# A change to a kernel

A Trainium2 kernel in raw Bass. Each change is traced through the code before it is run; then its result is given, and at the end why.

## The inputs

The reference program's inputs, by name, type and shape:

~~~text
x: float32 [6250, 96]
src: int32 [206250]
dst: int32 [206250]
edge_attr_96: float32 [206250, 96]
L0_gnn_W_self1: float32 [96, 96]
L0_gnn_W_neigh1: float32 [96, 96]
L0_gnn_W_pool: float32 [96, 96]
L0_gnn_b_pool: float32 [96]
L0_gnn_W_self2: float32 [96, 96]
L0_gnn_W_neigh2: float32 [96, 96]
L0_gnn_g1: float32 [96]
L0_gnn_beta1: float32 [96]
L0_gnn_g2: float32 [96]
L0_gnn_beta2: float32 [96]
L1_gnn_Wq: float32 [96, 96]
L1_gnn_bq: float32 [96]
L1_gnn_Wk: float32 [96, 96]
L1_gnn_bk: float32 [96]
L1_gnn_We: float32 [96, 96]
L1_gnn_be: float32 [96]
L1_gnn_Wv: float32 [96, 96]
L1_gnn_bv: float32 [96]
~~~

## The kernel

This version passes the check below. Parts that the changes do not touch are left out, as marked.

~~~python
import concourse.bass as bass
from concourse import mybir
from contextlib import ExitStack
F32 = mybir.dt.float32
BF16 = mybir.dt.bfloat16
I32 = mybir.dt.int32
ALU = mybir.AluOpType
ACT = mybir.ActivationFunctionType
AX = mybir.AxisListType
N, D, E = 6250, 96, 206250
H = 8
HD = D // H
P = 128
J = 4
GE = P * J
FULL = E // GE
TAIL = E - FULL * GE
R = 4
TURNS = -(-(FULL + 1) // R)
NG = TURNS * R
W = 64
NT = -(-N // P)
NFULL = N // P
NTAIL = N - NFULL * P
NP = NT * P
K7 = 7
KC = K7 * P
NK = NT // K7
NCH = 14
CH = NP // NCH
LAST = N - (NCH - 1) * CH
TRANS = 3
XTURNS = 1 + -(-NT // (TRANS * R))
HALVES = ((0, 4), (4, K7))
DSUM = D + 1
DMSG = D + H
PAD_DST = -1
EC = 125
NEC = E // EC
EPS = 1e-5
AHEAD = 4
def build(nc, x, src, dst, src_m, src_t, dst_m, dst_t, prv_m, prv_t, nxt_m, nxt_t, edge_attr, Ws1, Wn1, Wp, bp, Ws2, Wn2,
          g1, be1, g2, be2, Wq, bq, Wk, bk, We, be, Wv, bv, out):
    ctx = ExitStack()
    with ctx:
        def sb(name, shape, dt=F32):
            return ctx.enter_context(nc.sbuf_tensor(name, shape, dt))
        def sem(name):
            return ctx.enter_context(nc.semaphore(name))
        counts_row = nc.dram_tensor("counts_row", (NP,), F32, kind="Internal").ap()
        kv_table = nc.dram_tensor("kv_table", (NP, 2 * D), F32, kind="Internal").ap()
        xN = sb("xN", [P, NT, D])
        stage = sb("stage", [P, NT, 2 * D])
        xT = sb("xT", [DSUM, NP])
        acc = sb("acc", [P, 2, NP])
# ... lines 56 to 65 left out
        S = sb("S", [P, R, 2 * J, W])
# ... lines 67 to 110 left out
        hn = prod[:, :, :].rearrange("p b c -> p (b c)")[:, 0:K7 * D].rearrange("p (k c) -> p k c", k=K7)
# ... lines 112 to 118 left out
        kT, qT, vT = flat[0:D, 0:NP], acc[0:D, 1, :], xT[0:D, :]
        kq = prod[0:D, 0, 0:EC]
        msgs = msg[0:DMSG, :, :, :].rearrange("p b j c -> p (b j c)")
        vE, weight, weighted = msgs[:, 0:EC], msgs[:, EC:2 * EC], msgs[:, 2 * EC:3 * EC]
        same_head = kvg[0:D, 0, :, :].rearrange("p j c -> p (j c)")[:, 0:DMSG]
        bank = [ctx.enter_context(nc.psum_tensor(f"bank{k}", [P, 512], F32)) for k in range(8)]
        s_x, s_w, s_wp, s_wb, s_gb = sem("s_x"), sem("s_w"), sem("s_wp"), sem("s_wb"), sem("s_gb")
        s_src, s_dst, s_prv, s_nxt = sem("s_src"), sem("s_dst"), sem("s_prv"), sem("s_nxt")
        s_kvtab, s_out = sem("s_kvtab"), sem("s_out")
        s_gat = [sem(f"s_gat{r}") for r in range(R)]
        s_kvg = [sem(f"s_kvg{r}") for r in range(R)]
        s_ea = [sem(f"s_ea{r}") for r in range(R)]
        s_tail = sem("s_tail")
        s_zero, s_pads, s_iden = sem("s_zero"), sem("s_pads"), sem("s_iden")
        s_v = sem("s_v")
        s_base, s_baseP, s_rel = sem("s_base"), sem("s_baseP"), sem("s_rel")
        s_ones = sem("s_ones")
        s_idx, s_free0, s_S, s_xe, s_xec, s_hpT = (sem("s_idx"), sem("s_free0"), sem("s_S"), sem("s_xe"),
                                                   sem("s_xec"), sem("s_hpT"))
# ... lines 138 to 142 left out
        s_stat, s_u, s_z, s_hN, s_lst, s_mv, s_sd, s_rs, s_nb, s_x1 = (
            sem("s_stat"), sem("s_u"), sem("s_z"), sem("s_hN"), sem("s_lst"), sem("s_mv"), sem("s_sd"), sem("s_rs"),
            sem("s_nb"), sem("s_x1"))
        s_h, s_row = sem("s_h"), sem("s_row")
        s_x1T, s_x1c, s_kv, s_kvD, s_kvA = sem("s_x1T"), sem("s_x1c"), sem("s_kv"), sem("s_kvD"), sem("s_kvA")
# ... lines 148 to 161 left out
        s_wv, s_nz, s_hn, s_add, s_lst2, s_mv2, s_sd2, s_rs2, s_nb2, s_fin = (
            sem("s_wv"), sem("s_nz"), sem("s_hn"), sem("s_add"), sem("s_lst2"), sem("s_mv2"), sem("s_sd2"),
            sem("s_rs2"), sem("s_nb2"), sem("s_fin"))
        def ready(i, r):
            return i * R + (r + 1 + AHEAD)
        def freed(i, r, depth):
            return i * R + (r + 1 + AHEAD - depth)
        def landed(i, r, per_turn):
            return (i + r // R) * per_turn + per_turn
        def wait_past(eng, s, value):
            if not (isinstance(value, int) and value <= 0):
                eng.wait_ge(s, value)
        def pipeline(eng, turn, lag, turns=TURNS, per=R, peel=0, between=lambda: None):
            peel = max(peel, -(-lag // per))
            for p in range(peel):
                turn(p, range(per), lambda r: p * per + r >= 0)
                if p == 0:
                    between()
            with eng.Fori(peel, turns) as i:
                turn(i, range(per), lambda r: True)
            turn(turns, range(lag), lambda r: r < 0)
        def own_tiles(i, r):
            g = (i - 1) * R + r if isinstance(i, int) else NT
            return range(0) if g < 0 else range(min(g * TRANS, NT), min((g + 1) * TRANS, NT))
        def irregular(eng):
            eng.wait_ge(s_flag_c, 1)
            flag = eng.value_load(flag_i[0:1, 0:1], min_val=0, max_val=2 * E)
            return eng.If(flag > 0)
        block = ctx.enter_context(nc.Block())
        @block.sync
        def _(sp):
            def edges(to, main, tail, done):
                n = tail.shape[0]
                sp.dma_start(to[:, 0:FULL * J], main).then_inc(done, 16)
                sp.dma_start(to[0:n // J, FULL * J:(FULL + 1) * J],
                             tail[0:n // J * J].rearrange("(p j) -> p j", j=J)).then_inc(done, 16)
                sp.dma_start(to[n // J:n // J + 1, FULL * J:FULL * J + n % J],
                             tail[n // J * J:n].rearrange("(a j) -> a j", a=1)).then_inc(done, 16)
# ... lines 200 to 202 left out
            edges(dst_i, dst_m, dst_t, s_dst)
            sp.dma_start(w_pool[0:D, :], Wp[:, :]).then_inc(s_wp, 16)
            sp.dma_start(w_pool[D:DSUM, :], bp.rearrange("(a c) -> a c", a=1)).then_inc(s_wp, 16)
            sp.wait_ge(s_pads, 3)
            edges(prv_i, prv_m, prv_t, s_prv)
            sp.wait_ge(s_pads, 4)
            edges(nxt_i, nxt_m, nxt_t, s_nxt)
            sp.wait_ge(s_zero, 1)
            sp.wait_ge(s_rel, 1)
            sp.dma_start(xN[:, 0:NFULL, :], x[0:NFULL * P, :].rearrange("(t p) c -> p t c", p=P)).then_inc(s_x, 16)
            sp.dma_start(xN[0:NTAIL, NFULL, :], x[NFULL * P:N, :]).then_inc(s_x, 16)
            for w, v in ((w_self1, Ws1), (w_neigh1, Wn1), (w_self2, Ws2), (w_neigh2, Wn2)):
                sp.dma_start(w[:, :], v[:, :]).then_inc(s_w, 16)
            for w, v, b in ((w_kv[:, 0:D], Wk, bk), (w_kv[:, D:2 * D], Wv, bv),
                            (w_q[:, :], Wq, bq), (w_e[:, :], We, be)):
                sp.dma_start(w[0:D, :], v[:, :]).then_inc(s_wb, 16)
                sp.dma_start(w[D:D + 1, :], b.rearrange("(a c) -> a c", a=1)).then_inc(s_wb, 16)
            with nc.allow_non_contiguous_dma(reason="four columns of 96 numbers"):
                for n, v in enumerate((g1, be1, g2, be2)):
                    sp.dma_start(gb[:, n:n + 1], v.rearrange("(c a) -> c a", a=1)).then_inc(s_gb, 16)
            def load_ends(c, done):
                for n, a in enumerate((src, dst)):
                    sp.dma_start(ends_i[:, n, :], a[bass.ds(c * EC, EC)].rearrange("(a c) -> a c", a=1)
                                 ).then_inc(done, 16)
# ... lines 227 to 230 left out
            sp.wait_ge(s_deg, 1)
            sp.dma_start(counts, acc[D:DSUM, 0, :].rearrange("a (p t) -> a p t", t=NT)).then_inc(s_row, 16)
            sp.wait_ge(s_deg, 2)
            sp.dma_start(counts_row.rearrange("(p t) -> p t", t=NT), counts).then_inc(s_row, 16)
            sp.wait_ge(s_row, 32)
            sp.dma_start(countsB, counts_row.rearrange("(a n) -> a n", a=1).to_broadcast([D, NP])
                         ).then_inc(s_row, 16)
            def store_table(i, k0, k1):
                sp.dma_start(kv_table[bass.ds(i * KC + k0 * P, (k1 - k0) * P), :].rearrange("(t p) c -> p t c", p=P),
                             stage[:, bass.ds(i * K7 + k0, k1 - k0), :]).then_inc(s_kvtab, 16)
            with sp.Fori(0, NK - 1) as i:
                sp.wait_ge(s_kvD, i * 2 + 2)
                sp.wait_ge(s_kvA, i * 2 + 2)
                store_table(i, 0, K7)
            for n, (k0, k1) in enumerate(HALVES):
# ... lines 246 to 249 left out
            def load_group(i, r, ea_src):
                sp.wait_ge(s_T, freed(i, r, R))
                ea_src()
# ... lines 253 to 278 left out
            def store(i, tiles):
                sp.wait_ge(s_fin, i * K7 + K7)
                sp.dma_start(out[bass.ds(i * KC, tiles * P), :].rearrange("(t p) c -> p t c", p=P),
                             xN[:, bass.ds(i * K7, tiles), :]).then_inc(s_out, 16)
# ... lines 283 to 302 left out
                def gather(i, r):
                    pool.wait_ge(s_i, ready(i, r))
                    pool.sem_inc(s_tick, 1)
                    pool.wait_ge(s_free, freed(i, r, R))
                    pool.sem_inc(s_tick, 1)
                    some = 1 if isinstance(i, int) and i * R + r > FULL else J
                    for j in range(some):
                        pool.indirect_dma_start(
                            out=to[:, r, j, :], out_offset=None, in_=table,
                            in_offset=bass.IndirectOffsetOnAxis(ap=idx[:, r, j:j + 1], axis=0)
                        ).then_inc(s_done[r], 16 * J // some)
# ... lines 314 to 329 left out
            def last_residual():
                k0, k1 = HALVES[1]
                with pool.Fori(0, NK) as i:
                    own = bass.ds(i * K7 + k0, k1 - k0)
                    pool.wait_ge(s_hn, i * 2 + 2)
                    pool.sem_inc(s_tick, 1)
                    pool.tensor_tensor(xN[:, own, :], xN[:, own, :], hn[:, k0:k1, :], ALU.add).then_inc(s_add, 1)
# ... lines 337 to 350 left out
        def copy_indices(act, i, r, s_done, s_i):
            act.wait_ge(s_done[r % R], landed(i, r, 16 * J))
            act.copy(idx[:, r % R, :], src_all[:, bass.ds((i * R + (r + R)) * J, J)]).then_inc(s_i, 1)
        @block.scalar
        def _(act):
# ... lines 356 to 364 left out
                def front_copy(r):
                    copy_indices(act, i, r, s_gat, s_idx)
                    act.wait_ge(s_xe, ready(i, r))
                    act.wait_ge(s_scan, freed(i, r, 2))
                    act.copy(xeC[0:D, r % 2, :], bank[0][0:D, :])
                    act.copy(keepC[:, r % 2, :], bank[1][0:D, :]).then_inc(s_xec, 1)
                def back_copy(r):
                    act.wait_ge(s_back, ready(i, r))
                    act.wait_ge(s_max, freed(i, r, 2))
                    act.copy(scanE[:, r % 2, :, :],
                             bank[4 + r % 2][:, 0:J * D].rearrange("p (j c) -> p j c", j=J)).then_inc(s_bcp, 1)
# ... lines 376 to 380 left out
            def zero_half():
                act.wait_ge(s_bad, 1)
                act.copy(acc[:, 1, NP // 2:NP], eps_col[:, 1:2].to_broadcast([P, NP - NP // 2])).then_inc(s_free0, 1)
            pipeline(act, turn1, 2, between=zero_half)
            def linear(m, first):
                def chunk(i, steps, live):
                    for r in steps:
                        c = i * 2 + r
                        act.wait_ge(s_lin, c + (first + 1))
                        act.copy(acc[0:D, m, bass.ds(c * CH, CH)], bank[r % 2][0:D, 0:CH]).then_inc(s_linc, 1)
                return chunk
            pipeline(act, linear(1, 0), 0, NCH // 2, 2)
# ... lines 393 to 396 left out
            def nodes(i, steps, live):
                def branch2(t):
                    o2 = acc[0:D, 1, bass.ds(t * KC, KC)]
                    act.activation(o2, o2, ACT.Identity, bias=shs[:, :], scale=ga[:, 1:2]).then_inc(s_u, 1)
                def transposed(t):
                    act.wait_ge(s_x1T, t + 1)
                    for h, (k0, k1) in enumerate(HALVES):
                        last = act.copy(xT[0:D, bass.ds(t * KC + k0 * P, (k1 - k0) * P)],
                                        bank[2 + h][0:D, 0:(k1 - k0) * P])
                    last.then_inc(s_x1c, 1)
                def copies(t):
                    for n, tiles in ((1, 2), (3, 1)):
                        act.wait_ge(s_kv, t * 4 + (n + 1))
                        act.copy(stage[:, bass.ds(t * K7 + 2 * n, tiles), :].rearrange("p a c -> p (a c)"),
                                 bank[4 + n][:, 0:tiles * 2 * D]).then_inc(s_kvA, 1)
                def normalize(t):
                    act.wait_ge(s_mv, t + 1)
                    act.activation(lnr[:, :], lnmv[:, :, 1:2].rearrange("p t a -> p (t a)"), ACT.Sqrt,
                                   bias=eps_col[:, 0:1]).then_inc(s_sd, 1)
                    act.wait_ge(s_nb, t + 1)
                    for k in range(K7):
                        last = act.activation(xN[:, bass.ds(t * K7 + k, 1), :].rearrange("p a c -> p (a c)"),
                                              bank[k // 4][:, (k % 4) * D:(k % 4 + 1) * D], ACT.Identity,
                                              bias=lnb[:, k:k + 1], scale=lnr[:, k:k + 1])
                    last.then_inc(s_x1, 1)
                for r in steps:
                    if live(r - 3):
                        transposed(i + (r - 3))
                    if live(r - 2):
                        normalize(i + (r - 2))
                    if live(r - 3):
                        copies(i + (r - 3))
                    if live(r):
                        branch2(i + r)
            pipeline(act, nodes, 3, NK, 1)
            act.copy(idx[:, :, :].rearrange("p r j -> p (r j)"), src_all[:, 0:R * J]).then_inc(s_idx2, R + AHEAD)
            def turn2(i, steps, live):
                def window(r):
                    base = act.value_load(base_i[0:1, bass.ds(i * R + r, 1)], min_val=0, max_val=N - W)
                    act.wait_ge(s_q, freed(i, r, 2))
                    act.copy(xwin[:, r % 2, :], xT[:, bass.ds(base, W)]).then_inc(s_xw, 1)
                def T_copy(r):
                    act.wait_ge(s_T, ready(i, r))
                    act.wait_ge(s_EQ, freed(i, r, 2))
                    act.copy(eaC[0:D, r % 2, :], bank[0][0:D, :])
                    act.copy(stC[:, r % 2, :], bank[1][0:W, :]).then_inc(s_tc, 1)
                def exp(r):
                    act.wait_ge(s_clip, ready(i, r))
                    act.wait_ge(s_agg, freed(i, r, 2))
                    act.activation(msg[:, r % 2, :, D:DMSG], sc[:, r % 2, :].rearrange("p (j h) -> p j h", j=J),
                                   ACT.Exp).then_inc(s_exp, 1)
                for r in steps:
                    if live(r):
                        window(r)
                        T_copy(r)
                    if live(r - 2):
                        copy_indices(act, i, r - 2, s_kvg, s_idx2)
                        exp(r - 2)
            pipeline(act, turn2, 2)
            with irregular(act):
                with act.Fori(0, NEC) as c:
# ... lines 458 to 460 left out
                    act.activation(weight, weight, ACT.Exp).then_inc(s_w2, 1)
            def last_norm(i, steps, live):
                if live(-1):
                    t0 = i - 1
                    act.wait_ge(s_nb2, t0 + 1)
                    for k in range(K7):
                        t = t0 * K7 + k
                        row = xN[:, bass.ds(t, 1), :].rearrange("p a c -> p (a c)")
                        act.activation(row, row, ACT.Identity, bias=lnb[:, k:k + 1],
                                       scale=lnr[:, k:k + 1]).then_inc(s_fin, 1)
                if live(0):
                    wait_past(act, s_fin, i * K7)
                    act.wait_ge(s_mv2, i + 1)
                    act.activation(lnr[:, :],
                                   lnmv[:, :, 1:2].rearrange("p t a -> p (t a)"), ACT.Sqrt,
                                   bias=eps_col[:, 0:1]).then_inc(s_sd2, 1)
            pipeline(act, last_norm, 1, NK, 1)
        @block.vector
        def _(dve):
            steps = [0]
            def step(ins):
                steps[0] += 1
                ins.then_inc(s_v, 1)
                dve.wait_ge(s_v, steps[0])
# ... lines 485 to 514 left out
            def one_hot(i, r, cols, s_used, s_made):
                dve.wait_ge(s_used, freed(i, r, R))
                dve.tensor_tensor(S[:, r % R, 0:cols * J, :], iotaW[:, :].unsqueeze(1).to_broadcast([P, cols * J, W]),
                                  rel[:, bass.ds(i * R + r, 1), 0:cols, :].rearrange("p a b j -> p (a b j)")
                                  .unsqueeze(2).to_broadcast([P, cols * J, W]),
                                  ALU.is_equal).then_inc(s_made, 1)
# ... lines 521 to 525 left out
                def running_max(r):
                    dve.wait_ge(s_hpT, ready(i, r))
                    dve.wait_ge(s_back, freed(i, r, 2))
                    dve.wait_ge(s_scan, freed(i, r, 1))
                    dve.tensor_tensor_scan(out=scan[:, r % 2, :], data0=keepC[:, r % 2, :],
                                           data1=bank[2 + r % 2][0:D, :],
                                           initial=scan[:, (r + 1) % 2, GE - 1:GE], op0=ALU.mult,
                                           op1=ALU.max).then_inc(s_scan, 1)
                def add_window(r, rows, m, s_part, s_own):
                    base = dve.value_load(base_i[0:1, bass.ds(i * R + r, 1)], min_val=0, max_val=N - W)
                    dve.wait_ge(s_part, ready(i, r))
                    dve.wait_ge(s_own, freed(i, r, 1))
                    a = acc[0:rows, m, bass.ds(base, W)]
                    dve.tensor_tensor(a, a, bank[6 + m][0:rows, 0:W], ALU.add).then_inc(s_own, 1)
                def features(i, r):
                    tiles = own_tiles(i, r)
                    if len(tiles):
                        dve.wait_ge(s_sum, ready(i, r))
                        dve.tensor_copy(xT[0:D, tiles[0] * P:(tiles[-1] + 1) * P], bank[6][0:D, W:W + len(tiles) * P])
# ... lines 545 to 554 left out
            def find_irregular():
                step(dve.scalar_tensor_tensor(out=spare, in0=before, scalar=0.0, in1=tmpE[:, :, :], op0=ALU.add,
                                              op1=ALU.is_gt, accum_out=bad[:, 0:1]))
                step(dve.tensor_scalar(spare, rel[:, :, 0, :], float(W - 1), 0.0, ALU.is_gt, ALU.add,
                                       accum_out=bad[:, 1:2]))
                dve.tensor_tensor(bad[:, 0:1], bad[:, 0:1], bad[:, 1:2], ALU.add).then_inc(s_bad, 1)
                dve.memset(acc[:, 1, 0:NP // 2], 0.0).then_inc(s_free0, 1)
                dve.wait_ge(s_free0, 3)
# ... lines 563 to 623 left out
            step(dve.tensor_tensor(sh[:, :], gv[:, :, 1], sh[:, :], ALU.subtract))
            dve.tensor_tensor(shs[:, :], sh[:, 0:1], sh[:, 1:2], ALU.add).then_inc(s_z, 1)
            def layer_norm_stats(i, source, s_st, s_m):
                dve.sem_inc(s_tick, 1)
                for k in range(K7):
                    dve.bn_stats(lnst[:, k, :], source(k)).then_inc(s_st, 1)
                dve.wait_ge(s_st, i * K7 + K7)
                dve.sem_inc(s_tick, 1)
                for k in range(K7):
                    last = dve.bn_aggr(lnmv[:, k, :], lnst[:, k, :])
                last.then_inc(s_m, 1)
            def layer_norm_scale(i, s_s, s_r, s_n):
                dve.wait_ge(s_s, i + 1)
                dve.reciprocal(lnr[:, :], lnr[:, :]).then_inc(s_r, 1)
                dve.wait_ge(s_r, i + 1)
                dve.scalar_tensor_tensor(out=lnb[:, :], in0=lnmv[:, :, 0:1].rearrange("p t a -> p (t a)"),
                                         scalar=-1.0, in1=lnr[:, :], op0=ALU.mult, op1=ALU.mult).then_inc(s_n, 1)
            def nodes(i, steps, live):
                def leaky(t):
                    o1, o2 = acc[0:D, 0, bass.ds(t * KC, KC)], acc[0:D, 1, bass.ds(t * KC, KC)]
                    dve.wait_ge(s_u, t + 1)
                    dve.scalar_tensor_tensor(out=o1, in0=o1, scalar=ga[:, 0:1], in1=o2, op0=ALU.mult,
                                             op1=ALU.add).then_inc(s_z, 1)
                    dve.wait_ge(s_z, t * 2 + 2)
                    dve.scalar_tensor_tensor(out=o2, in0=o1, scalar=0.01, in1=o1, op0=ALU.mult,
                                             op1=ALU.max).then_inc(s_z, 1)
                def copies(t):
                    for n in (0, 2):
                        dve.wait_ge(s_kv, t * 4 + (n + 1))
                        dve.tensor_copy(stage[:, bass.ds(t * K7 + 2 * n, 2), :].rearrange("p a c -> p (a c)"),
                                        bank[4 + n][:, 0:4 * D]).then_inc(s_kvD, 1)
                for r in steps:
                    if live(r):
                        leaky(i + r)
                    if live(r - 1):
                        dve.wait_ge(s_hN, i + (r - 1) + 1)
                        layer_norm_stats(i + (r - 1), lambda k: bank[k // 4][:, (k % 4) * D:(k % 4 + 1) * D],
                                         s_lst, s_mv)
                    if live(r - 1):
                        layer_norm_scale(i + (r - 1), s_sd, s_rs, s_nb)
                    if live(r - 2):
                        copies(i + (r - 2))
            pipeline(dve, nodes, 2, NK, 1)
            dve.wait_ge(s_free0, 4)
            def general_attention(dve):
                dve.wait_ge(s_kvtab, 16 * (NK + 1))
                with dve.Fori(0, NCH) as c:
                    at = bass.ds(c * CH, CH)
                    dve.wait_ge(s_kqv, c + 1)
                    for n, to in enumerate((kT, qT, vT)):
                        last = dve.tensor_copy(to[:, at], bank[n][0:D, 0:CH])
                    last.then_inc(s_kqvc, 1)
                dve.wait_ge(s_kqvc, NCH)
                dve.memset(msgs[D:DMSG, 0:EC], 1.0)
                dve.sem_inc(s_used2, 1)
                dve.memset(acc[0:DMSG, 0, :], 0.0).then_inc(s_edge2, 1)
                dve.wait_ge(s_edge2, 1)
                with dve.Fori(0, NEC) as c:
                    dve.wait_ge(s_ends2, c * 48 + 48)
                    dve.sem_inc(s_tick, 1)
                    with dve.Fori(0, EC) as e:
                        a, b = (dve.value_load(ends_i[0:1, n, bass.ds(e, 1)], min_val=0, max_val=N - 1)
                                for n in range(2))
                        dve.tensor_tensor(kq[:, bass.ds(e, 1)], kT[:, bass.ds(a, 1)], qT[:, bass.ds(b, 1)],
                                          ALU.mult).then_inc(s_kq, 1)
                        dve.tensor_copy(vE[0:D, bass.ds(e, 1)], vT[:, bass.ds(a, 1)]).then_inc(s_kq, 1)
                    dve.wait_ge(s_kq, (c + 1) * (2 * EC))
                    dve.wait_ge(s_eE, c + 1)
                    dve.tensor_tensor(kq, kq, bank[1][0:D, 0:EC], ALU.mult).then_inc(s_kqe, 1)
                    dve.wait_ge(s_dot, c + 1)
                    dve.tensor_scalar(weight, bank[2][0:DMSG, 0:EC], 5.0, -5.0, ALU.min, ALU.max
                                      ).then_inc(s_dotc, 1)
                    dve.wait_ge(s_w2, c + 1)
                    dve.tensor_tensor(weighted, vE, weight, ALU.mult).then_inc(s_wd, 1)
                    dve.wait_ge(s_wd, c + 1)
                    dve.sem_inc(s_tick, 1)
                    with dve.Fori(0, EC) as e:
                        b = dve.value_load(ends_i[0:1, 1, bass.ds(e, 1)], min_val=0, max_val=N - 1)
                        dve.wait_ge(s_edge2, c * EC + e + 1)
                        dve.sem_inc(s_tick, 1)
                        to = acc[0:DMSG, 0, bass.ds(b, 1)]
                        dve.tensor_tensor(to, to, weighted[:, bass.ds(e, 1)], ALU.add).then_inc(s_edge2, 1)
                    dve.sem_inc(s_used2, 1)
                dve.wait_ge(s_edge2, E + 1)
                dve.sem_inc(s_made1, 1)
            def turn2(i, steps, live):
                def products_e(r):
                    b = r % 2
                    dve.wait_ge(s_kvg[r % R], landed(i, r, 16 * J))
                    dve.wait_ge(s_EQ, ready(i, r))
                    dve.wait_ge(s_p3, freed(i, r, 2))
                    dve.tensor_tensor(prod[:, b, :].rearrange("p (j c) -> p j c", j=J), kvg[:, r % R, :, 0:D],
                                      bank[2 + b][:, 0:J * D].rearrange("p (j c) -> p j c", j=J),
                                      ALU.mult).then_inc(s_p1, 1)
                def products_q(r):
                    b = r % 2
                    dve.wait_ge(s_p1, ready(i, r))
                    dve.tensor_tensor(prod[:, b, :], prod[:, b, :], bank[4 + b][:, 0:J * D],
                                      ALU.mult).then_inc(s_p2, 1)
                def head_sums(r):
                    b = r % 2
                    dve.wait_ge(s_p2, ready(i, r))
                    dve.wait_ge(s_exp, freed(i, r, 2))
                    dve.reduce_sum(sc[:, b, :], prod[:, b, :].rearrange("p (h d) -> p h d", d=HD),
                                   AX.X).then_inc(s_p3, 1)
                def queries(r):
                    dve.wait_ge(s_q, ready(i, r))
                    dve.wait_ge(s_agg, freed(i, r, 3))
                    dve.wait_ge(s_EQ, freed(i, r, 2))
                    dve.tensor_copy(qwin[:, r % 2, :], bank[6 + (r + 1) % 2][0:W, W:W + D]).then_inc(s_qc, 1)
                def clip(r):
                    b = r % 2
                    dve.wait_ge(s_p3, ready(i, r))
                    dve.tensor_scalar(sc[:, b, :], sc[:, b, :], 5.0, -5.0, ALU.min, ALU.max).then_inc(s_clip, 1)
                def message(r):
                    b = r % 2
                    dve.wait_ge(s_exp, ready(i, r))
                    dve.tensor_tensor(msg[:, b, :, 0:D].rearrange("p j (h d) -> p j h d", d=HD),
                                      kvg[:, r % R, :, D:2 * D].rearrange("p j (h d) -> p j h d", d=HD),
                                      msg[:, b, :, D:DMSG].unsqueeze(3).to_broadcast([P, J, H, HD]),
                                      ALU.mult).then_inc(s_msg, 1)
                def add_window(r):
                    base = dve.value_load(base_i[0:1, bass.ds(i * R + r, 1)], min_val=0, max_val=N - W)
                    dve.wait_ge(s_agg, ready(i, r))
                    dve.wait_ge(s_acc2, freed(i, r, 1))
                    a = acc[0:DMSG, 0, bass.ds(base, W)]
                    dve.tensor_tensor(a, a, bank[6 + r % 2][0:DMSG, 0:W], ALU.add).then_inc(s_acc2, 1)
                for r in steps:
                    if live(r - 2):
                        products_e(r - 2)
                    if live(r):
                        one_hot(i, r, 1, s_agg, s_S2)
                    if live(r - 2):
                        products_q(r - 2)
                    if live(r - 3):
                        message(r - 3)
                    if live(r - 2):
                        head_sums(r - 2)
                    if live(r - 4):
                        add_window(r - 4)
                    if live(r - 2):
                        clip(r - 2)
                    if live(r):
                        queries(r)
            pipeline(dve, turn2, 4)
            with irregular(dve):
                general_attention(dve)
            def last_norm(i, steps, live):
                if live(0):
                    dve.wait_ge(s_wv, i + 1)
                    wait_past(dve, s_hn, i * 2)
                    parts = []
                    for h, (k0, k1) in enumerate(HALVES):
                        rows = bank[h][:, 0:(k1 - k0) * DMSG]
                        parts.append((k0, k1, rows.rearrange("p (k c) -> p k c", c=DMSG)))
                    for k0, k1, rows in parts:
                        last = dve.tensor_scalar_add(nz[:, k0:k1, :], rows[:, :, D:DMSG], 1e-6)
                    last.then_inc(s_nz, 1)
                    dve.wait_ge(s_nz, i * 2 + 1)
                    dve.reciprocal(nz[:, :, :], nz[:, :, :]).then_inc(s_nz, 1)
                    dve.wait_ge(s_nz, i * 2 + 2)
                    wait_past(dve, s_add, i * 2)
                    for k0, k1, rows in parts:
                        dve.tensor_tensor(hn[:, k0:k1, :].rearrange("p k (h d) -> p k h d", d=HD),
                                          rows[:, :, 0:D].rearrange("p k (h d) -> p k h d", d=HD),
                                          nz[:, k0:k1, :].unsqueeze(3).to_broadcast([P, k1 - k0, H, HD]),
                                          ALU.mult).then_inc(s_hn, 1)
                    k0, k1 = HALVES[0]
                    own = bass.ds(i * K7, k1)
                    dve.wait_ge(s_hn, i * 2 + 1)
                    dve.tensor_tensor(xN[:, own, :], xN[:, own, :], hn[:, k0:k1, :], ALU.add).then_inc(s_add, 1)
                if live(-1):
                    layer_norm_scale(i - 1, s_sd2, s_rs2, s_nb2)
                if live(0):
                    dve.wait_ge(s_add, i * 2 + 2)
                    wait_past(dve, s_mv2, i)
                    layer_norm_stats(i, lambda k: xN[:, bass.ds(i * K7 + k, 1), :].rearrange("p a c -> p (a c)"),
                                     s_lst2, s_mv2)
            pipeline(dve, last_norm, 1, NK, 1)
        @block.tensor
        def _(pe):
            for s in (s_xe, s_hpT, s_sum, s_back, s_max, s_T, s_q, s_EQ, s_agg):
                pe.sem_inc(s, AHEAD)
            pe.wait_ge(s_iden, 6)
            pe.wait_ge(s_base, 1)
            pe.matmul(bank[7][:, 0:NG], first_row[:, :], tmpE[:, :, 0], start=True, stop=True).then_inc(s_baseP, 1)
            pe.wait_ge(s_wp, 32)
            pe.wait_ge(s_rel, 1)
            def turn1(i, steps, live):
                def front(r):
                    pe.wait_ge(s_gat[r], landed(i, r, 16 * J))
                    pe.wait_ge(s_xec, freed(i, r, 1))
                    for j in range(J):
                        pe.transpose(bank[0][0:D, j:GE:J], xg[:, r, j, 0:D], ident[:, :])
                    for j in range(J):
                        last = pe.matmul(bank[1][0:D, j:GE:J],
                                         keep[:, bass.ds(i * R + r, 1), j].to_broadcast([P, D]), identb[:, :],
                                         start=True, stop=True)
                    last.then_inc(s_xe, 1)
                def pool_layer(r):
                    b = r % 2
                    pe.wait_ge(s_xec, ready(i, r))
                    pe.wait_ge(s_scan, freed(i, r, 2))
                    pe.matmul(bank[2 + b][0:D, :], w_pool[:, :], xeC[:, b, :], start=True,
                              stop=True).then_inc(s_hpT, 1)
                def sums(r):
                    pe.wait_ge(s_S, ready(i, r))
                    pe.wait_ge(s_acc, freed(i, r, 1))
                    for n, t in enumerate(own_tiles(i, r)):
                        pe.transpose(bank[6][0:D, W + n * P:W + (n + 1) * P], xN[:, t, :], ident[:, :])
                    for j in range(J):
                        last = pe.matmul(bank[6][0:DSUM, 0:W], xg[:, r, j, :], S[:, r % R, j, :],
                                         start=j == 0, stop=j == J - 1)
                    last.then_inc(s_sum, 1)
                def back(r):
                    b = r % 2
                    pe.wait_ge(s_scan, ready(i, r))
                    pe.wait_ge(s_bcp, freed(i, r, 2))
                    for j in range(J):
                        last = pe.transpose(bank[4 + b][:, j * D:(j + 1) * D], scan[:, b, j:GE:J], ident[0:D, 0:D])
                    last.then_inc(s_back, 1)
                def ends(r):
                    b = r % 2
                    pe.wait_ge(s_bcp, ready(i, r))
                    pe.wait_ge(s_accm, freed(i, r, 1))
                    for j in range(J):
                        last = pe.matmul(bank[7][0:D, 0:W], scanE[:, b, j, :], S[:, r % R, J + j, :],
                                         start=j == 0, stop=j == J - 1)
                    last.then_inc(s_max, 1)
# ... lines 853 to 857 left out
                    if live(r - 3):
                        ends(r - 3)
                    if live(r):
                        sums(r)
                    if live(r - 2):
                        back(r - 2)
            pipeline(pe, turn1, 3, peel=XTURNS, between=lambda: pe.wait_ge(s_x, 32))
            pe.wait_ge(s_acc, NG + AHEAD)
            pe.wait_ge(s_accm, NG + AHEAD)
            pe.wait_ge(s_bad, 1)
            pe.matmul(bank[7][0:1, 0:1], bad[:, 0:1], ones_col[:, :], start=True, stop=True).then_inc(s_flag, 1)
            with irregular(pe):
                with pe.Fori(0, NCH) as c:
                    pe.matmul(bank[0][0:D, 0:CH], w_pool[:, :], xT[:, bass.ds(c * CH, CH)], start=True,
                              stop=True).then_inc(s_hp, 1)
                    pe.wait_ge(s_hpc, c + 1)
                pe.wait_ge(s_made0, 1)
            pe.wait_ge(s_w, 64)
            def linear(m, first, ws, wn):
                def chunk(i, steps, live):
                    for r in steps:
                        c = i * 2 + r
                        at = bass.ds(c * CH, CH)
                        if m == 0:
                            pe.wait_ge(s_mean, c + 1)
                        wait_past(pe, s_linc, c + (first - 1))
                        o = bank[r % 2][0:D, 0:CH]
                        pe.matmul(o, ws[:, :], xT[0:D, at], start=True, stop=False)
                        pe.matmul(o, wn[:, :], acc[0:D, m, at], start=False, stop=True).then_inc(s_lin, 1)
                return chunk
            pipeline(pe, linear(1, 0, w_self2, w_neigh2), 0, NCH // 2, 2, peel=1)
            pipeline(pe, linear(0, NCH, w_self1, w_neigh1), 0, NCH // 2, 2)
            for i in range(NK + 2):
                if 1 <= i <= NK:
                    pe.wait_ge(s_h, i)
                    wait_past(pe, s_x1, i - 1)
                    for k in range(K7):
                        at = ((i - 1) * K7 + k) * P
                        last = pe.transpose(bank[k // 4][:, (k % 4) * D:(k % 4 + 1) * D], acc[0:D, 0, at:at + P],
                                            ident[0:D, 0:D])
                    last.then_inc(s_hN, 1)
                t = i - 2
                if t >= 0:
                    pe.wait_ge(s_x1, t + 1)
                    wait_past(pe, s_x1c, t)
                    for k in range(K7):
                        last = pe.transpose(bank[2 + k // 4][0:D, (k % 4) * P:(k % 4 + 1) * P],
                                            xN[:, t * K7 + k, :], ident[:, :])
                    last.then_inc(s_x1T, 1)
                    pe.wait_ge(s_x1c, t + 1)
                    for n in range(4):
                        if t > 0:
                            pe.wait_ge(s_kvA if n % 2 else s_kvD, (t - 1) * 2 + n // 2 + 1)
                        for k in range(2 * n, min(2 * n + 2, K7)):
                            last = pe.matmul(bank[4 + n][:, (k % 2) * 2 * D:(k % 2 + 1) * 2 * D],
                                             xT[:, (t * K7 + k) * P:(t * K7 + k + 1) * P], w_kv[:, :],
                                             start=True, stop=True)
                        last.then_inc(s_kv, 1)
            pe.wait_ge(s_kvA, 2 * NK)
            pe.wait_ge(s_kvD, 2 * NK)
            def turn2(i, steps, live):
                def transposes(r):
                    b = r % 2
                    pe.wait_ge(s_ea[r], i * 16 + 16)
                    pe.wait_ge(s_tc, freed(i, r, 1))
                    pe.wait_ge(s_S2, ready(i, r))
                    for j in range(J):
                        pe.transpose(bank[0][0:D, j * P:(j + 1) * P], ea[:, r, j, :], ident[:, :])
                    for j in range(J):
                        last = pe.transpose(bank[1][0:W, j * P:(j + 1) * P], S[:, r % R, j, :], ident[:, :])
                    last.then_inc(s_T, 1)
                def expand(r):
                    b = r % 2
                    pe.wait_ge(s_tc, ready(i, r))
                    pe.wait_ge(s_qc, ready(i, r))
                    pe.wait_ge(s_p2, freed(i, r, 2))
                    for j in range(J):
                        pe.matmul(bank[2 + b][:, j * D:(j + 1) * D], eaC[:, b, j * P:(j + 1) * P], w_e[:, :],
                                  start=True, stop=True)
                    for j in range(J):
                        last = pe.matmul(bank[4 + b][:, j * D:(j + 1) * D], stC[:, b, j * P:(j + 1) * P],
                                         qwin[:, b, :], start=True, stop=True)
                    last.then_inc(s_EQ, 1)
                def queries(r):
                    pe.wait_ge(s_xw, ready(i, r))
                    wait_past(pe, s_acc2, freed(i, r, 5))
                    pe.wait_ge(s_qc, freed(i, r, 2))
                    pe.matmul(bank[6 + (r + 1) % 2][0:W, W:W + D], xwin[:, r % 2, :], w_q[:, :], start=True,
                              stop=True).then_inc(s_q, 1)
                def aggregate(r):
                    b = r % 2
                    pe.wait_ge(s_msg, ready(i, r))
                    pe.wait_ge(s_acc2, freed(i, r, 2))
                    for j in range(J):
                        last = pe.matmul(bank[6 + b][0:DMSG, 0:W], msg[:, b, j, :], S[:, r % R, j, :],
                                         start=j == 0, stop=j == J - 1)
                    last.then_inc(s_agg, 1)
                for r in steps:
                    if live(r - 1):
                        expand(r - 1)
                    if live(r):
                        transposes(r)
                        queries(r)
                    if live(r - 3):
                        aggregate(r - 3)
            pipeline(pe, turn2, 3)
            pe.wait_ge(s_acc2, NG + AHEAD)
            with irregular(pe):
# ... lines 966 to 972 left out
                with pe.Fori(0, NEC) as c:
                    pe.wait_ge(s_ends2, c * 48 + 48)
                    pe.transpose(bank[0][0:D, 0:EC], ea[0:EC, 0, 0, :], ident[0:EC, 0:EC]).then_inc(s_eaT, 1)
                    pe.wait_ge(s_eaTc, c + 1)
                    pe.matmul(bank[1][0:D, 0:EC], w_e[:, :], eaC[:, 0, 0:EC], start=True, stop=True).then_inc(s_eE, 1)
                    pe.wait_ge(s_kqe, c + 1)
                    pe.matmul(bank[2][0:DMSG, 0:EC], same_head, kq, start=True, stop=True).then_inc(s_dot, 1)
                    pe.wait_ge(s_dotc, c + 1)
                pe.wait_ge(s_made1, 1)
            for i in range(NK):
                wait_past(pe, s_hn, i * 2)
                for k in range(K7):
                    at = (i * K7 + k) * P
                    last = pe.transpose(bank[k // 4][:, (k % 4) * DMSG:(k % 4 + 1) * DMSG], acc[0:DMSG, 0, at:at + P],
                                        ident[0:DMSG, 0:DMSG])
                last.then_inc(s_wv, 1)
_WEIGHTS = ['L0_gnn_W_self1', 'L0_gnn_W_neigh1', 'L0_gnn_W_pool', 'L0_gnn_b_pool', 'L0_gnn_W_self2', 'L0_gnn_W_neigh2',
            'L0_gnn_g1', 'L0_gnn_beta1', 'L0_gnn_g2', 'L0_gnn_beta2', 'L1_gnn_Wq', 'L1_gnn_bq', 'L1_gnn_Wk',
            'L1_gnn_bk', 'L1_gnn_We', 'L1_gnn_be', 'L1_gnn_Wv', 'L1_gnn_bv']
def kernel(**inputs):
# ... lines 993 to 996 left out
    def split(a):
        whole = a[:FULL * GE].reshape(FULL, P, J).transpose(1, 0, 2).reshape(P, FULL * J)
        return _np.ascontiguousarray(whole), _np.ascontiguousarray(a[FULL * GE:])
# ... lines 1000 to 1007 left out
    for name, a in named:
        a = _np.ascontiguousarray(a)
        arrays[f"in_{name}_dram"] = a
        args.append(nc.dram_tensor(f"in_{name}_dram", a.shape, _mybir.dt.from_np(a.dtype), kind="ExternalInput").ap())
    args.append(nc.dram_tensor("out_0_dram", (N, D), _mybir.dt.float32, kind="ExternalOutput").ap())
# ... lines 1013 to 1015 left out
~~~

## The check

Each version is built for the chip and then run in the instruction-level simulator with its race detector on. The run must end, and the outputs must be finite and agree with the reference within bounds. A version can fail by a data race, a semaphore race, a deadlock, NaN or inf, wrong values, a read of memory that it has not written, or a refusal by the build. The simulator fills memory that was never written with NaN and refuses most reads of bytes that still belong to an earlier tile. The race detector takes semaphore waits and drains, with what follows from them, as order. Queue order serves between TensorE's matmuls and transposes, except in the row-tile case below; on another engine it does not order a compute instruction's write after an earlier compute instruction's read, whatever the distance. It also counts as data races, when nothing orders them, two engines on one PSUM bank and 32-partition quadrant, reads included; two matmuls from different row tiles of one tiling mode into one bank and quadrant; and two Pool instructions in which different Q7 cores both read or both write the same 16 partitions, the cores being counted from each operand's start partition. A wait on an engine's compute instruction covers its earlier compute instructions. Most reads of SBUF or PSUM bytes last written under another tensor's name are refused, padding included.

## Change 1, to the kernel above

~~~diff
--- before.py
+++ after.py
@@ -122,7 +122,8 @@
         vE, weight, weighted = msgs[:, 0:EC], msgs[:, EC:2 * EC], msgs[:, 2 * EC:3 * EC]
         same_head = kvg[0:D, 0, :, :].rearrange("p j c -> p (j c)")[:, 0:DMSG]
         bank = [ctx.enter_context(nc.psum_tensor(f"bank{k}", [P, 512], F32)) for k in range(8)]
-        s_x, s_w, s_wp, s_wb, s_gb = sem("s_x"), sem("s_w"), sem("s_wp"), sem("s_wb"), sem("s_gb")
+        s_x = [sem(f"s_x_part{k}") for k in range(NK)]
+        s_w, s_wp, s_wb, s_gb = sem("s_w"), sem("s_wp"), sem("s_wb"), sem("s_gb")
         s_src, s_dst, s_prv, s_nxt = sem("s_src"), sem("s_dst"), sem("s_prv"), sem("s_nxt")
         s_kvtab, s_out = sem("s_kvtab"), sem("s_out")
         s_gat = [sem(f"s_gat{r}") for r in range(R)]
@@ -177,9 +178,12 @@
                 turn(p, range(per), lambda r: p * per + r >= 0)
                 if p == 0:
                     between()
-            with eng.Fori(peel, turns) as i:
-                turn(i, range(per), lambda r: True)
+            if peel < turns:
+                with eng.Fori(peel, turns) as i:
+                    turn(i, range(per), lambda r: True)
             turn(turns, range(lag), lambda r: r < 0)
+        def node_rows(t, k):
+            return bank[t % 2 * 2 + k // 4][:, (k % 4) * D:(k % 4 + 1) * D]
         def own_tiles(i, r):
             g = (i - 1) * R + r if isinstance(i, int) else NT
             return range(0) if g < 0 else range(min(g * TRANS, NT), min((g + 1) * TRANS, NT))
@@ -208,9 +212,12 @@
             sp.wait_ge(s_pads, 4)
             edges(nxt_i, nxt_m, nxt_t, s_nxt)
             sp.wait_ge(s_zero, 1)
-            sp.wait_ge(s_rel, 1)
-            sp.dma_start(xN[:, 0:NFULL, :], x[0:NFULL * P, :].rearrange("(t p) c -> p t c", p=P)).then_inc(s_x, 16)
-            sp.dma_start(xN[0:NTAIL, NFULL, :], x[NFULL * P:N, :]).then_inc(s_x, 16)
+            for i in range(NK):
+                sp.wait_ge(s_xe, ready(0, 2 * i))
+                tiles = min(K7, NFULL - i * K7)
+                sp.dma_start(xN[:, i * K7:i * K7 + tiles, :],
+                             x[i * KC:i * KC + tiles * P, :].rearrange("(t p) c -> p t c", p=P)).then_inc(s_x[i], 16)
+            sp.dma_start(xN[0:NTAIL, NFULL, :], x[NFULL * P:N, :]).then_inc(s_x[NK - 1], 16)
             for w, v in ((w_self1, Ws1), (w_neigh1, Wn1), (w_self2, Ws2), (w_neigh2, Wn2)):
                 sp.dma_start(w[:, :], v[:, :]).then_inc(s_w, 16)
             for w, v, b in ((w_kv[:, 0:D], Wk, bk), (w_kv[:, D:2 * D], Wv, bv),
@@ -402,13 +409,13 @@
                     act.wait_ge(s_x1T, t + 1)
                     for h, (k0, k1) in enumerate(HALVES):
                         last = act.copy(xT[0:D, bass.ds(t * KC + k0 * P, (k1 - k0) * P)],
-                                        bank[2 + h][0:D, 0:(k1 - k0) * P])
+                                        bank[4 + h][0:D, 0:(k1 - k0) * P])
                     last.then_inc(s_x1c, 1)
                 def copies(t):
                     for n, tiles in ((1, 2), (3, 1)):
                         act.wait_ge(s_kv, t * 4 + (n + 1))
                         act.copy(stage[:, bass.ds(t * K7 + 2 * n, tiles), :].rearrange("p a c -> p (a c)"),
-                                 bank[4 + n][:, 0:tiles * 2 * D]).then_inc(s_kvA, 1)
+                                 bank[6 + n % 2][:, 0:tiles * 2 * D]).then_inc(s_kvA, 1)
                 def normalize(t):
                     act.wait_ge(s_mv, t + 1)
                     act.activation(lnr[:, :], lnmv[:, :, 1:2].rearrange("p t a -> p (t a)"), ACT.Sqrt,
@@ -416,7 +423,7 @@
                     act.wait_ge(s_nb, t + 1)
                     for k in range(K7):
                         last = act.activation(xN[:, bass.ds(t * K7 + k, 1), :].rearrange("p a c -> p (a c)"),
-                                              bank[k // 4][:, (k % 4) * D:(k % 4 + 1) * D], ACT.Identity,
+                                              node_rows(t, k), ACT.Identity,
                                               bias=lnb[:, k:k + 1], scale=lnr[:, k:k + 1])
                     last.then_inc(s_x1, 1)
                 for r in steps:
@@ -428,7 +435,7 @@
                         copies(i + (r - 3))
                     if live(r):
                         branch2(i + r)
-            pipeline(act, nodes, 3, NK, 1)
+            pipeline(act, nodes, 3, NK, 1, peel=NK)
             act.copy(idx[:, :, :].rearrange("p r j -> p (r j)"), src_all[:, 0:R * J]).then_inc(s_idx2, R + AHEAD)
             def turn2(i, steps, live):
                 def window(r):
@@ -651,19 +658,19 @@
                     for n in (0, 2):
                         dve.wait_ge(s_kv, t * 4 + (n + 1))
                         dve.tensor_copy(stage[:, bass.ds(t * K7 + 2 * n, 2), :].rearrange("p a c -> p (a c)"),
-                                        bank[4 + n][:, 0:4 * D]).then_inc(s_kvD, 1)
+                                        bank[6][:, 0:4 * D]).then_inc(s_kvD, 1)
                 for r in steps:
                     if live(r):
                         leaky(i + r)
                     if live(r - 1):
                         dve.wait_ge(s_hN, i + (r - 1) + 1)
-                        layer_norm_stats(i + (r - 1), lambda k: bank[k // 4][:, (k % 4) * D:(k % 4 + 1) * D],
+                        layer_norm_stats(i + (r - 1), lambda k: node_rows(i + (r - 1), k),
                                          s_lst, s_mv)
                     if live(r - 1):
                         layer_norm_scale(i + (r - 1), s_sd, s_rs, s_nb)
                     if live(r - 2):
                         copies(i + (r - 2))
-            pipeline(dve, nodes, 2, NK, 1)
+            pipeline(dve, nodes, 2, NK, 1, peel=NK)
             dve.wait_ge(s_free0, 4)
             def general_attention(dve):
                 dve.wait_ge(s_kvtab, 16 * (NK + 1))
@@ -769,18 +776,24 @@
             with irregular(dve):
                 general_attention(dve)
             def last_norm(i, steps, live):
+                parts = []
+                for h, (k0, k1) in enumerate(HALVES):
+                    rows = bank[i % 2 * 2 + h][:, 0:(k1 - k0) * DMSG]
+                    parts.append((k0, k1, rows.rearrange("p (k c) -> p k c", c=DMSG)))
                 if live(0):
                     dve.wait_ge(s_wv, i + 1)
                     wait_past(dve, s_hn, i * 2)
-                    parts = []
-                    for h, (k0, k1) in enumerate(HALVES):
-                        rows = bank[h][:, 0:(k1 - k0) * DMSG]
-                        parts.append((k0, k1, rows.rearrange("p (k c) -> p k c", c=DMSG)))
                     for k0, k1, rows in parts:
                         last = dve.tensor_scalar_add(nz[:, k0:k1, :], rows[:, :, D:DMSG], 1e-6)
                     last.then_inc(s_nz, 1)
                     dve.wait_ge(s_nz, i * 2 + 1)
                     dve.reciprocal(nz[:, :, :], nz[:, :, :]).then_inc(s_nz, 1)
+                if live(-1):
+                    t = i - 1
+                    dve.wait_ge(s_add, t * 2 + 2)
+                    wait_past(dve, s_mv2, t)
+                    layer_norm_stats(t, lambda k: xN[:, t * K7 + k, :], s_lst2, s_mv2)
+                if live(0):
                     dve.wait_ge(s_nz, i * 2 + 2)
                     wait_past(dve, s_add, i * 2)
                     for k0, k1, rows in parts:
@@ -789,17 +802,12 @@
                                           nz[:, k0:k1, :].unsqueeze(3).to_broadcast([P, k1 - k0, H, HD]),
                                           ALU.mult).then_inc(s_hn, 1)
                     k0, k1 = HALVES[0]
-                    own = bass.ds(i * K7, k1)
+                    own = xN[:, i * K7:i * K7 + k1, :]
                     dve.wait_ge(s_hn, i * 2 + 1)
-                    dve.tensor_tensor(xN[:, own, :], xN[:, own, :], hn[:, k0:k1, :], ALU.add).then_inc(s_add, 1)
+                    dve.tensor_tensor(own, own, hn[:, k0:k1, :], ALU.add).then_inc(s_add, 1)
                 if live(-1):
                     layer_norm_scale(i - 1, s_sd2, s_rs2, s_nb2)
-                if live(0):
-                    dve.wait_ge(s_add, i * 2 + 2)
-                    wait_past(dve, s_mv2, i)
-                    layer_norm_stats(i, lambda k: xN[:, bass.ds(i * K7 + k, 1), :].rearrange("p a c -> p (a c)"),
-                                     s_lst2, s_mv2)
-            pipeline(dve, last_norm, 1, NK, 1)
+            pipeline(dve, last_norm, 1, NK, 1, peel=NK)
         @block.tensor
         def _(pe):
             for s in (s_xe, s_hpT, s_sum, s_back, s_max, s_T, s_q, s_EQ, s_agg):
@@ -830,6 +838,7 @@
                     pe.wait_ge(s_S, ready(i, r))
                     pe.wait_ge(s_acc, freed(i, r, 1))
                     for n, t in enumerate(own_tiles(i, r)):
+                        pe.wait_ge(s_x[t // K7], 32 if t // K7 == NK - 1 else 16)
                         pe.transpose(bank[6][0:D, W + n * P:W + (n + 1) * P], xN[:, t, :], ident[:, :])
                     for j in range(J):
                         last = pe.matmul(bank[6][0:DSUM, 0:W], xg[:, r, j, :], S[:, r % R, j, :],
@@ -861,7 +870,7 @@
                         sums(r)
                     if live(r - 2):
                         back(r - 2)
-            pipeline(pe, turn1, 3, peel=XTURNS, between=lambda: pe.wait_ge(s_x, 32))
+            pipeline(pe, turn1, 3, peel=XTURNS)
             pe.wait_ge(s_acc, NG + AHEAD)
             pe.wait_ge(s_accm, NG + AHEAD)
             pe.wait_ge(s_bad, 1)
@@ -890,10 +899,10 @@
             for i in range(NK + 2):
                 if 1 <= i <= NK:
                     pe.wait_ge(s_h, i)
-                    wait_past(pe, s_x1, i - 1)
+                    wait_past(pe, s_x1, i - 2)
                     for k in range(K7):
                         at = ((i - 1) * K7 + k) * P
-                        last = pe.transpose(bank[k // 4][:, (k % 4) * D:(k % 4 + 1) * D], acc[0:D, 0, at:at + P],
+                        last = pe.transpose(node_rows(i - 1, k), acc[0:D, 0, at:at + P],
                                             ident[0:D, 0:D])
                     last.then_inc(s_hN, 1)
                 t = i - 2
@@ -901,15 +910,14 @@
                     pe.wait_ge(s_x1, t + 1)
                     wait_past(pe, s_x1c, t)
                     for k in range(K7):
-                        last = pe.transpose(bank[2 + k // 4][0:D, (k % 4) * P:(k % 4 + 1) * P],
+                        last = pe.transpose(bank[4 + k // 4][0:D, (k % 4) * P:(k % 4 + 1) * P],
                                             xN[:, t * K7 + k, :], ident[:, :])
                     last.then_inc(s_x1T, 1)
                     pe.wait_ge(s_x1c, t + 1)
                     for n in range(4):
-                        if t > 0:
-                            pe.wait_ge(s_kvA if n % 2 else s_kvD, (t - 1) * 2 + n // 2 + 1)
+                        wait_past(pe, s_kvA if n % 2 else s_kvD, t * 2 + n // 2)
                         for k in range(2 * n, min(2 * n + 2, K7)):
-                            last = pe.matmul(bank[4 + n][:, (k % 2) * 2 * D:(k % 2 + 1) * 2 * D],
+                            last = pe.matmul(bank[6 + n % 2][:, (k % 2) * 2 * D:(k % 2 + 1) * 2 * D],
                                              xT[:, (t * K7 + k) * P:(t * K7 + k + 1) * P], w_kv[:, :],
                                              start=True, stop=True)
                         last.then_inc(s_kv, 1)
@@ -980,10 +988,10 @@
                     pe.wait_ge(s_dotc, c + 1)
                 pe.wait_ge(s_made1, 1)
             for i in range(NK):
-                wait_past(pe, s_hn, i * 2)
+                wait_past(pe, s_hn, (i - 1) * 2)
                 for k in range(K7):
                     at = (i * K7 + k) * P
-                    last = pe.transpose(bank[k // 4][:, (k % 4) * DMSG:(k % 4 + 1) * DMSG], acc[0:DMSG, 0, at:at + P],
+                    last = pe.transpose(bank[i % 2 * 2 + k // 4][:, (k % 4) * DMSG:(k % 4 + 1) * DMSG], acc[0:DMSG, 0, at:at + P],
                                         ident[0:DMSG, 0:DMSG])
                 last.then_inc(s_wv, 1)
 _WEIGHTS = ['L0_gnn_W_self1', 'L0_gnn_W_neigh1', 'L0_gnn_W_pool', 'L0_gnn_b_pool', 'L0_gnn_W_self2', 'L0_gnn_W_neigh2',
~~~

### Trace

1. Hunks in order.
 - `s_x` becomes seven semaphores.
 - `pipeline` skips an empty `Fori`, and `node_rows` is added over banks 0-3.
 - SP loads `xN` in seven parts, gated by `s_xe` instead of `s_rel`.
 - ACT `transposed` reads banks 4,5; `copies` reads bank 7; `normalize` reads `node_rows`; ACT `nodes` is fully peeled.
 - DVE `copies` reads bank 6; its stats read `node_rows`; `nodes` is fully peeled.
 - DVE `last_norm` alternates bank pairs, runs stats of chunk i-1 between the reciprocal and `hn`, and is fully peeled.
 - PE `sums` waits on `s_x[t // K7]`, and the `between` wait is gone.
 - PE node transposes use alternating pairs and wait for `s_x1` i-2; x1 transposes go to 4,5; kv goes to 6,7 with new waits.
 - PE final transposes use alternating pairs and wait for `s_hn` (i-1)*2.

2. Numbers: NT=49, NFULL=48, NTAIL=106, KC=896, NK=7, TURNS=101, XTURNS=6, AHEAD=4. The x parts: i=0..5 move 7 tiles each, and i=6 moves min(7, 48-42)=6 tiles, rows 5376 to 6144. The tail adds rows 6144 to 6250 into tile 48. So `s_x[6]` reaches 32 and the others 16, as `32 if t // K7 == NK - 1 else 16` asks. All 49 tiles are covered, and `s_zero` is still awaited before them.

3. Is the dropped `sp.wait_ge(s_rel, 1)` missed? `ready(0, 2*i)` is 2i+5. PE adds 4 to `s_xe` first, then passes `pe.wait_ge(s_rel, 1)`, and only then runs `front`. A value of 5 therefore needs front 0, which follows the `s_rel` wait. The order is kept through PE.

4. Can SP and PE lock? Part 6 needs `s_xe` 17, that is 13 fronts (groups 0 to 12). Part c is first read at tile 7c, in g = 7c//3: g=0 for c=0 (group 4), g=2 for c=1 (group 6), g=14 for c=6 (group 18). The releases need front groups 0, 2 and 12, each issued earlier on PE. `turn1` and the waits printed before it ask SP only for `s_wp`, index arrays and x, all issued before this loop, within it or, for the tail, right after it; `s_w` is awaited after `turn1`. Some lines of `turn1` and `gathers` are left out and are not guessed at. Parts are waited for on PE before every transposed tile, so later ACT writes of `xN` follow the loads too.

5. Full peel: with peel=7 and per=1, trips p=0..6 are live where p+r>=0, then `turn(7, range(lag), r<0)` drains. ACT epilogue: transposed(4), normalize(5), copies(4); transposed(5), normalize(6), copies(5); transposed(6), copies(6). DVE: stats(6), scale(6), copies(5); copies(6). Every chunk occurs once, and t is an int for `t % 2`.

6. Node banks. PE at i writes chunk i-1 in pair (i-1)%2 and waits for `s_x1` >= i-2, meaning chunk i-3, the pair's last user, is normalized. `normalize` itself waits on `s_mv` and `s_nb`, so DVE's bank reads are done as well. At i=1 and i=2 no wait applies: banks 0,1 last held `linear`, copied by ACT before the `branch2` that `leaky` needs; banks 2,3 last held `pool_layer`, whose scans PE awaited in `back`. DVE on chunk t+1 and ACT on chunk t now use different pairs, so no bank is shared.

7. kv banks. Bank 6 takes n=0,2 and bank 7 takes n=1,3. Use number t*2+n//2 waits for exactly that many copies: at t=0 0,0,1,1; at t=3 6,6,7,7; at t=6 12,12,13,13. Each semaphore has one incrementing engine. Before `nodes`, `s_acc`, `s_accm` and the flag wait clear banks 6,7. Banks 4,5 for x1 are guarded by `wait_past(pe, s_x1c, t)`.

8. Does the tighter kv wait close a cycle? kv(t) n=2 now needs DVE copies(t) n=0, which follows stats(t+1) and scale(t+1). Stats(t+1) needs hN(t+1), issued by PE at i=t+2 before kv(t). Scale(t+1) needs the Sqrt of ACT trip t+3, behind transposed(t), whose x1T(t) also precedes kv(t). ACT then waits for `s_nb`, which DVE gives before copies(t). ACT copies(t) n=1 needs only n=1's matmuls, issued before PE waits at n=2. No cycle.

9. The loosened `s_x1` wait formerly carried order for the small buffers. ACT's Sqrt(t+1) writes `lnr` after ACT's activations(t) read it, and ACT queue order does not serve there. `transposed(t)` stands directly before `normalize(t+1)` and waits for `s_x1T` t+1, whose PE transposes waited for `s_x1` t+1. That orders it for t=0..5, the epilogue included. `lnb` written by scale(t+1) follows the same Sqrt through `s_sd`.

10. `lnmv`: bn_aggr(t+1) overwrites what STT(t) on DVE read. For t+1<=6 the wait on `s_st` in `layer_norm_stats` is on bn_stats issued after STT(t), and a wait on an engine's compute instruction covers its earlier compute instructions. ACT's read at Sqrt(t) is behind `s_sd`, awaited by reciprocal(t). `lnst`: bn_stats(t+1) follows bn_aggr(t) through `s_mv`, ACT, `s_sd`. This holds at chunk 6, where no `leaky` separates them.

11. `last_norm` on DVE. Trip i: nz(i), stats(i-1), hn(i), add(i), scale(i-1). nz is overwritten after `s_hn` i*2. Stats(t) waits for `s_add` 2t+2, one from DVE and one from Pool per chunk; Pool cannot add chunk t+1 before hn(t+1), which DVE issues later, so the count has one meaning. hn(i) still waits for `s_add` i*2. `lnst` is guarded by `s_mv2` t; bn_aggr(t) is behind the `s_lst2` wait, covering STT(t-1). Epilogue i=7 builds `parts` on banks 2,3 but does not read them.

12. ACT there: Sqrt(i) waits for `s_fin` 7i and `s_mv2` i+1, given by DVE trip i+1 before its scale(i) waits for `s_sd2`. hn(i+1), in between, needs only Pool's add(i), and wv(i+1) needs hn(i-1). No cycle. In-place normalization of `xN` follows `s_nb2`, after the bn_stats reads.

13. Final PE banks: chunk i waits for `s_hn` 2(i-1), so both reads of chunk i-2 on that pair are finished: i=2 needs 2, i=6 needs 10. Chunk 1 takes banks 2,3 unguarded; their last readers, `products_e`, precede the final `add_window` awaited as `s_acc2` NG+AHEAD, and in the irregular path `s_dotc` and `s_made1` cover bank 2. Widths are 4*104=416 and 384 columns, inside one 512-word bank as the Trainium skill's PSUM page requires.

14. Weighing: no fault was found. The riskiest access is ACT's Sqrt writing `lnr` under the looser `s_x1` wait, closed by `act.wait_ge(s_x1T, t + 1)` in the preceding `transposed`. What remains is hidden use of `s_x` or SP-fed data within unseen lines. The forecast is a pass.

Verdict before the run: it passes the check (chance of passing: 88 in 100).

### Result

The version passed the check.

## Why change 1 passed

A near version failed with a semaphore race:

~~~text
SemaphoreRace: PE (I-4121) waits for semaphore $100 s_x >= 16, which can be met by SP (I-72) (incremented it to 16) and also by SP (I-76) (incremented it to 48): on hardware the wait may pass after either.
~~~

From that version to this one (the hunks that bear on the fault; 14 others are left out):

~~~diff
--- before.py
+++ after.py
@@ -123,5 +123,6 @@
         same_head = kvg[0:D, 0, :, :].rearrange("p j c -> p (j c)")[:, 0:DMSG]
         bank = [ctx.enter_context(nc.psum_tensor(f"bank{k}", [P, 512], F32)) for k in range(8)]
-        s_x, s_w, s_wp, s_wb, s_gb = sem("s_x"), sem("s_w"), sem("s_wp"), sem("s_wb"), sem("s_gb")
+        s_x = [sem(f"s_x_part{k}") for k in range(NK)]
+        s_w, s_wp, s_wb, s_gb = sem("s_w"), sem("s_wp"), sem("s_wb"), sem("s_gb")
         s_src, s_dst, s_prv, s_nxt = sem("s_src"), sem("s_dst"), sem("s_prv"), sem("s_nxt")
         s_kvtab, s_out = sem("s_kvtab"), sem("s_out")
@@ -213,6 +217,6 @@
                 tiles = min(K7, NFULL - i * K7)
                 sp.dma_start(xN[:, i * K7:i * K7 + tiles, :],
-                             x[i * KC:i * KC + tiles * P, :].rearrange("(t p) c -> p t c", p=P)).then_inc(s_x, 16)
-            sp.dma_start(xN[0:NTAIL, NFULL, :], x[NFULL * P:N, :]).then_inc(s_x, 16)
+                             x[i * KC:i * KC + tiles * P, :].rearrange("(t p) c -> p t c", p=P)).then_inc(s_x[i], 16)
+            sp.dma_start(xN[0:NTAIL, NFULL, :], x[NFULL * P:N, :]).then_inc(s_x[NK - 1], 16)
             for w, v in ((w_self1, Ws1), (w_neigh1, Wn1), (w_self2, Ws2), (w_neigh2, Wn2)):
                 sp.dma_start(w[:, :], v[:, :]).then_inc(s_w, 16)
@@ -834,5 +839,5 @@
                     pe.wait_ge(s_acc, freed(i, r, 1))
                     for n, t in enumerate(own_tiles(i, r)):
-                        pe.wait_ge(s_x, (t // K7 + 1) * 16 + (16 if t == NFULL else 0))
+                        pe.wait_ge(s_x[t // K7], 32 if t // K7 == NK - 1 else 16)
                         pe.transpose(bank[6][0:D, W + n * P:W + (n + 1) * P], xN[:, t, :], ident[:, :])
                     for j in range(J):
~~~

The place most easily broken is the split load of `xN`: seven parts plus a tail, all issued by SP, with PE transposing early tiles while later parts may still be in flight.

In the near version every part used `.then_inc(s_x, 16)`, and PE waited for `(t // K7 + 1) * 16 + (16 if t == NFULL else 0)`. Its message names the fault: the wait `s_x >= 16` "can be met by SP (I-72)", which took the count to 16, "and also by SP (I-76)", which took it to 48. A count of 48 is three DMAs, so I-76 is likely the third part. One running count does not say which part has landed.

The rule comes from the message. The Trainium skill's DMA page agrees: DMAs can complete out of issue order, and two in flight on one semaphore can satisfy a wait before the first has landed, so each that is awaited separately while others may be in flight needs its own.

This version has `s_x[i]` per part and `pe.wait_ge(s_x[t // K7], 32 if t // K7 == NK - 1 else 16)`. Parts 0 to 5 have one DMA each. Part 6 has two, but every tile 42 to 48 waits for the full 32, which needs both. The near version's harm on a chip was not run.

The trace in hindsight. The forecast was right. Step 2 decided it: 16 for six semaphores and 32 for the last, matching the waits. It checked totals but did not say why one shared count would be unsafe, and step 14 ranked the `lnr` write as riskiest instead; the near run puts the closest known danger at `s_x`.

Step 12, "needs only Pool's add(i)", is false: hn(i+1) waits for `s_add` 2i+2, which counts DVE's add too, and for `s_nz` 2i+4. No cycle follows, since those are DVE's own earlier instructions. Step 13's width of 384 is not one of the final banks': they hold 4*104=416 and 3*104=312 columns, and 384 is 4*D, the width of the node rows and of a kv copy; all fit in 512.

Steps 4 and 14 left unseen lines of `turn1` and `gathers` open. The pass settles, for the simulator, that no hidden use of `s_x` and no deadlock there breaks the run.

To carry over. When one bulk DMA is split into parts that a consumer awaits one by one, check that each separately awaited part has its own semaphore, and that any semaphore shared by several DMAs is awaited only at its full total, unless the increments that a wait does not count are ordered after the wait or after the increments that it counts.
